# A change to a kernel

A Trainium2 kernel in raw Bass. Each change is traced through the code before it is run; then its result is given, and at the end why.

## The inputs

From the reference program:

~~~python
kernel_name = 'mk_dlrm_tower_d1_rec_r8_64d8f0'
~~~

The reference program's inputs, by name, type and shape:

~~~text
dense_ctx: float32 [512, 16]
ids: int32 [512, 39]
tbl_0: float32 [125000, 16]
tbl_1: float32 [1250, 16]
tbl_2: float32 [1000, 16]
tbl_3: float32 [1000, 16]
tbl_4: float32 [1000, 16]
tbl_5: float32 [1250, 16]
tbl_6: float32 [12500, 16]
tbl_7: float32 [1000, 16]
tbl_8: float32 [1250, 16]
tbl_9: float32 [12500, 16]
tbl_10: float32 [1250, 16]
tbl_11: float32 [125000, 16]
tbl_12: float32 [1000, 16]
tbl_13: float32 [1000, 16]
tbl_14: float32 [1000, 16]
tbl_15: float32 [1250, 16]
tbl_16: float32 [1250, 16]
tbl_17: float32 [125000, 16]
tbl_18: float32 [125000, 16]
tbl_19: float32 [125000, 16]
tbl_20: float32 [12500, 16]
tbl_21: float32 [1000, 16]
tbl_22: float32 [125000, 16]
tbl_23: float32 [1250, 16]
tbl_24: float32 [125000, 16]
tbl_25: float32 [125000, 16]
tbl_26: float32 [125000, 16]
tbl_27: float32 [12500, 16]
tbl_28: float32 [12500, 16]
tbl_29: float32 [125000, 16]
tbl_30: float32 [125000, 16]
tbl_31: float32 [1000, 16]
tbl_32: float32 [1000, 16]
tbl_33: float32 [12500, 16]
tbl_34: float32 [125000, 16]
tbl_35: float32 [125000, 16]
tbl_36: float32 [125000, 16]
tbl_37: float32 [1000, 16]
tbl_38: float32 [1250, 16]
W_top1: float32 [272, 512]
b_top1: float32 [512]
W_top2: float32 [512, 256]
b_top2: float32 [256]
W_top3: float32 [256, 1]
L0_rec_w0: float32 [39, 39, 128]
L0_rec_w1: float32 [39, 64, 128]
L0_rec_w2: float32 [39, 64, 128]
L0_rec_b0: float32 [128]
L0_rec_b1: float32 [128]
L0_rec_b2: float32 [128]
~~~

## The kernel

This version passes the check below.

~~~python
from contextlib import ExitStack
import numpy as np
import concourse.bass as bass
from concourse import mybir
F32 = mybir.dt.float32
F32R = mybir.dt.float32r
I32 = mybir.dt.int32
ALU = mybir.AluOpType
ACT = mybir.ActivationFunctionType
AX = mybir.AxisListType
P = 128
BATCH, FIELDS, DIM = 512, 39, 16
VOCABS = [125000, 1250, 1000, 1000, 1000, 1250, 12500, 1000, 1250, 12500, 1250, 125000, 1000, 1000,
          1000, 1250, 1250, 125000, 125000, 125000, 12500, 1000, 125000, 1250, 125000, 125000,
          125000, 12500, 12500, 125000, 125000, 1000, 1000, 12500, 125000, 125000, 125000, 1000, 1250]
LAYER = 128
HALF = LAYER // 2
N = 512
TB = N // DIM
TILES = BATCH // TB
OFFSETS = FIELDS // 2 + 1
OPC = P // FIELDS
ROWS0 = OPC * FIELDS
CHUNKS0 = -(-OFFSETS // OPC)
LAST0 = (OFFSETS - OPC * (CHUNKS0 - 1)) * FIELDS
CHUNKS = -(-FIELDS // 2)
X0_ROWS = FIELDS + OPC * CHUNKS0 - 1
GJ = -(-FIELDS * TB // P)
FULL_GP, REST_GJ = divmod(FIELDS * TB, GJ)
REPEAT_GP = (X0_ROWS - FIELDS) * TB // GJ
assert REPEAT_GP * GJ == (X0_ROWS - FIELDS) * TB
GROUPS0 = [("s", 0, 2), ("p", 4, 2), ("p", 6, 1), ("s", 2, 2)]
GROUPS12 = [("s", 0, 2), ("p", 2, 2), ("s", 4, 2), ("p", 6, 2), ("s", 8, 2), ("s", 10, 2),
            ("s", 12, 2), ("p", 14, 2), ("p", 18, 2), ("s", 16, 2)]
GROUPS = [GROUPS0, GROUPS12, GROUPS12]
QUAD = 4
QUADS = CHUNKS // QUAD
WIDE = 2
def of_kind(kind, layer):
    return [(c, k) for what, c, k in GROUPS[layer] if what == kind]
def up_to(kind, chunks):
    return sum(c + k <= chunks for c, k in of_kind(kind, 1))
def last_kind(q):
    return [kind for kind, c, k in GROUPS[1] if c + k <= QUAD * (q + 1)][-1]
S = [len(of_kind("s", layer)) for layer in range(3)]
PL = [len(of_kind("p", layer)) for layer in range(3)]
S_TILE, P_TILE = sum(S), sum(PL)
SPLIT_RING = 4
PSUM_RING = 2
PLAIN_RING = 5
assert P_TILE % PLAIN_RING == 0
assert 2 * S_TILE % SPLIT_RING == 0 and S_TILE % PSUM_RING == 0
H1, H2 = 512, 256
def build(nc, tables, ids, field_base, w0, w0_mirror, w1, w2, cin_bias, dense, wt1, bt1, wt2, bt2,
          wt3, y):
    x0_dram = nc.dram_tensor("x0_scratch", (TILES, X0_ROWS, N), F32, kind="Internal").ap()
    with ExitStack() as ctx:
        def sb(name, shape, dt=F32):
            return ctx.enter_context(nc.sbuf_tensor(name, shape, dt))
        def sem(name):
            return ctx.enter_context(nc.semaphore(name))
        ids_sb = sb("ids_sb", [P, TILES, GJ], I32)
        base_sb = sb("base_sb", [P, GJ], I32)
        rows_now = sb("rows_now", [P, 2, GJ], I32)
        gathered = sb("gathered", [P, 2, GJ * DIM])
        x0_pairs = sb("x0_pairs", [P, CHUNKS, N])
        x0_shifted = sb("x0_shifted", [P, CHUNKS0, N])
        x0_thrice = sb("x0_thrice", [P, N])
        xk_sb = sb("xk_sb", [P, 2, N])
        direct01 = sb("direct01", [P, N])
        direct2 = sb("direct2", [P, N])
        plain = sb("plain", [P, PLAIN_RING, WIDE, N])
        prod_hi = sb("prod_hi", [P, SPLIT_RING, WIDE, N], F32R)
        prod_lo = sb("prod_lo", [P, SPLIT_RING, WIDE, N], F32R)
        w_sb = [sb("w0_sb", [P, CHUNKS0, LAYER]), sb("w1_sb", [P, CHUNKS, LAYER]), sb("w2_sb", [P, CHUNKS, LAYER])]
        w0m_sb = sb("w0m_sb", [P, CHUNKS0, LAYER])
        w_hi = [sb(f"w{i}_hi", [P, S[i], WIDE, LAYER], F32R) for i in range(3)]
        w_lo = [sb(f"w{i}_lo", [P, S[i], WIDE, LAYER], F32R) for i in range(3)]
        bias = sb("bias", [P, 3])
        logits = sb("logits", [P, 2, BATCH])
        dense_sb = sb("dense_sb", [DIM, BATCH])
        wt1_sb = sb("wt1_sb", [P, 2, H1])
        wt1d_sb = sb("wt1d_sb", [DIM, H1])
        wt2_sb = sb("wt2_sb", [P, H1 // P, H2])
        wt3_sb = sb("wt3_sb", [P, H2 // P])
        bt1_sb = sb("bt1_sb", [P, H1 // P])
        bt2_sb = sb("bt2_sb", [P, H2 // P])
        y_sb = sb("y_sb", [1, BATCH])
        acc = [ctx.enter_context(nc.psum_tensor(f"acc{i}", [P, N], F32)) for i in range(2)]
        xk_ps = [ctx.enter_context(nc.psum_tensor(f"xk_ps{i}", [P, N], F32)) for i in range(2)]
        split = ctx.enter_context(nc.psum_tensor("split", [P, PSUM_RING, WIDE, N], F32))
        h1 = plain[:, 0:2].rearrange("p a b n -> p (a b) n")
        h2 = plain[:, 2]
        acc_h1 = split[:, :].rearrange("p a b n -> p (a b) n")
        acc_h2 = acc
        acc_y = xk_ps[0]
        ids_loaded = sem("ids_loaded")
        w0_loaded, w1_loaded, w2_loaded = sem("w0_loaded"), sem("w1_loaded"), sem("w2_loaded")
        bias_loaded, mlp_loaded = sem("bias_loaded"), sem("mlp_loaded")
        row_numbers = sem("row_numbers")
        rows_in = [sem(f"rows_in{i}") for i in range(2)]
        x0_stored = [sem(f"x0_stored{i}") for i in range(2)]
        shifted_in = sem("shifted_in")
        quad_in = [sem(f"quad_in{q}") for q in range(QUADS)]
        w0_added = sem("w0_added")
        w_rounded = sem("w_rounded")
        w_split = sem("w_split")
        split_ready, hi_ready, lo_ready, split_used = (
            sem("split_ready"), sem("hi_ready"), sem("lo_ready"), sem("split_used"))
        plain_ready, plain_used = sem("plain_ready"), sem("plain_used")
        acc_read = [sem(f"acc{i}_read") for i in range(3)]
        xk_in_psum = [sem(f"xk{i}_in_psum") for i in range(3)]
        xk_in_sbuf = [None, sem("xk1_in_sbuf"), sem("xk2_in_sbuf")]
        direct01_free, direct2_free = sem("direct01_free"), sem("direct2_free")
        h1_ready, h1_relu, h2_ready, h2_relu = sem("h1_ready"), sem("h1_relu"), sem("h2_ready"), sem("h2_relu")
        y_ready, y_copied, y_stored = sem("y_ready"), sem("y_copied"), sem("y_stored")
        def at(eng, t, per_tile, start=0):
            return start + per_tile * t if isinstance(t, int) else eng.snap(t * per_tile + start)
        def all_tiles(eng, tile):
            tile(0, 0)
            with eng.Fori(0, (TILES - 2) // 2) as turn:
                for i in (1, 2):
                    tile(eng.snap(turn * 2 + i), i % 2)
            tile(TILES - 1, (TILES - 1) % 2)
        def is_last(t):
            return isinstance(t, int) and t == TILES - 1
        def rows_of(layer):
            return ROWS0 if layer == 0 else P
        def over_chunks(xk, k):
            return xk.rearrange("p (o n) -> p o n", o=1).to_broadcast([xk.shape[0], k, N])
        def split_buffer(g, parity):
            return (S[0] + g + parity * S_TILE) % SPLIT_RING
        def psum_buffer(g):
            return (S[0] + g) % PSUM_RING
        def plain_buffer(g):
            return (PL[0] + g) % PLAIN_RING
        SHIFTED_INC = 16 * (OPC + 1)
        QUAD_INC = 16 * 2
        STORED_INC = 16 * 3
        block = ctx.enter_context(nc.Block())
        @block.sync
        def _(sp):
            sp.dma_start(ids_sb[:, :, :], ids.rearrange("t (p j) -> p t j", j=GJ)).then_inc(ids_loaded, 16)
            sp.dma_start(base_sb[:, :], field_base).then_inc(ids_loaded, 16)
            def load_shifted(t):
                a = x0_dram[t, 0]
                sp.dma_start(x0_thrice[0:ROWS0, :],
                             bass.AP(tensor=a.tensor, offset=a.offset, ap=[[0, OPC], [N, FIELDS], [1, N]])
                             ).then_inc(shifted_in, 16)
                for o in range(OPC):
                    sp.dma_start(x0_shifted[o * FIELDS:(o + 1) * FIELDS, :, :],
                                 bass.AP(tensor=a.tensor, offset=a.offset + o * N,
                                         ap=[[N, FIELDS], [OPC * N, CHUNKS0], [1, N]])
                                 ).then_inc(shifted_in, 16)
            def store(t, odd, half):
                sp.wait_ge(rows_in[odd], at(sp, half, 16 * GJ, 16 * GJ))
                a = x0_dram[t, 0]
                m = GJ * DIM
                for first, parts, width, to in ((0, FULL_GP, m, 0), (FULL_GP, 1, REST_GJ * DIM, FULL_GP * m),
                                                (0, REPEAT_GP, m, FIELDS * N)):
                    sp.dma_start(bass.AP(tensor=a.tensor, offset=a.offset + to, ap=[[m, parts], [1, width]]),
                                 gathered[first:first + parts, odd, 0:width]).then_inc(x0_stored[odd], 16)
            def load_quad(t, q):
                c = QUAD * q
                a = x0_dram[t, 0]
                for i in range(2):
                    sp.dma_start(x0_pairs[i * HALF:(i + 1) * HALF, c:c + QUAD, :],
                                 bass.AP(tensor=a.tensor, offset=a.offset + (2 * c + i) * N,
                                         ap=[[0, HALF], [2 * N, QUAD], [1, N]])
                                 ).then_inc(quad_in[q], 16)
            store(0, 0, 0)
            sp.wait_ge(x0_stored[0], STORED_INC)
            load_shifted(0)
            for q in range(QUADS):
                load_quad(0, q)
            store(1, 1, 0)
            sp.wait_ge(split_used, S[0])
            sp.wait_ge(x0_stored[1], STORED_INC)
            load_shifted(1)
            def next_quads(t, after_next=None, turn=None, odd=None):
                s, p = at(sp, t, S_TILE, S[0]), at(sp, t, P_TILE, PL[0])
                following = at(sp, t, 1, 1)
                if after_next is not None:
                    sp.wait_ge(x0_stored[odd], at(sp, turn, STORED_INC, 2 * STORED_INC))
                    sp.wait_ge(split_used, s + (S[1] + S[0]))
                    load_shifted(after_next)
                for q in range(QUADS):
                    if last_kind(q) == "s":
                        sp.wait_ge(split_used, s + (S[1] + S[0] + up_to("s", QUAD * (q + 1))))
                    else:
                        sp.wait_ge(plain_used, p + (PL[1] + PL[0] + up_to("p", QUAD * (q + 1))))
                    load_quad(following, q)
            with sp.Fori(0, (TILES - 2) // 2) as turn:
                for i in range(2):
                    after_next = sp.snap(turn * 2 + (i + 2))
                    store(after_next, i, sp.snap(turn + 1))
                    next_quads(sp.snap(turn * 2 + i), after_next, turn, i)
            next_quads(TILES - 2)
        @block.gpsimd
        def _(pool):
            pool.wait_ge(ids_loaded, 32)
            def number_rows(t, odd):
                pool.tensor_tensor(rows_now[:, odd, :],
                                   ids_sb[:, t, :] if isinstance(t, int) else
                                   ids_sb[:, bass.ds(t, 1), :].rearrange("p o j -> p (o j)"),
                                   base_sb[:, :], ALU.add).then_inc(row_numbers, 1)
                pool.wait_ge(row_numbers, 1)
            def gather(odd, j):
                pool.indirect_dma_start(
                    gathered[:, odd, j * DIM:(j + 1) * DIM], None, tables,
                    bass.IndirectOffsetOnAxis(ap=rows_now[:, odd, j:j + 1], axis=0)
                ).then_inc(rows_in[odd], 16)
            def multiply(layer, i, g, parity):
                c, k = of_kind("p", layer)[i]
                rows = rows_of(layer)
                x0 = x0_shifted if layer == 0 else x0_pairs
                xk = x0_thrice[0:rows, :] if layer == 0 else xk_sb[:, parity, :]
                nc.gpsimd.tensor_tensor(plain[0:rows, plain_buffer(g), 0:k, :], x0[0:rows, c:c + k, :],
                                        over_chunks(xk, k), ALU.mult).then_inc(plain_ready, 1)
            for t in range(2):
                number_rows(t, t)
                pool.sem_clear(row_numbers)
                for j in range(GJ):
                    gather(t, j)
            pool.wait_ge(shifted_in, SHIFTED_INC)
            for i in range(PL[0]):
                multiply(0, i, i - PL[0], 0)
            def tile(t, parity, half):
                p = at(pool, t, P_TILE, PL[0])
                quads = at(pool, t, QUAD_INC, QUAD_INC)
                shifted = at(pool, t, SHIFTED_INC, 2 * SHIFTED_INC)
                first = isinstance(t, int) and t == 0
                ahead = [] if isinstance(t, int) and t + 3 >= TILES else [2, 3] if first else [3]
                stored = at(pool, half, STORED_INC, STORED_INC * (1 + parity))
                gathers = [(a, j) for a in ahead for j in range(GJ)]
                steps = [(1, i) for i in range(PL[1])]
                if not is_last(t):
                    steps += [(0, i) for i in range(PL[0])]
                steps += [(2, i) for i in range(PL[2])]
                for n, (layer, i) in enumerate(steps):
                    if layer and not i:
                        pool.wait_ge(xk_in_sbuf[layer], t + 1)
                    if layer == 1:
                        pool.wait_ge(quad_in[of_kind("p", 1)[i][0] // QUAD], quads)
                    if layer == 0 and not i:
                        pool.wait_ge(shifted_in, shifted)
                    if not (isinstance(p, int) and p + n < PLAIN_RING):
                        pool.wait_ge(plain_used, p + (n + 1 - PLAIN_RING))
                    multiply(layer, i, n, parity)
                    for a, j in gathers[len(gathers) * n // len(steps):len(gathers) * (n + 1) // len(steps)]:
                        odd = (parity + a) % 2
                        if not j:
                            pool.wait_ge(x0_stored[odd], stored)
                            number_rows(at(pool, t, 1, a), odd)
                            pool.sem_clear(row_numbers)
                        gather(odd, j)
            tile(0, 0, 0)
            with pool.Fori(0, (TILES - 4) // 2) as turn:
                for i in (1, 2):
                    tile(pool.snap(turn * 2 + i), i % 2, pool.snap(turn + i // 2))
            for t in range(TILES - 3, TILES):
                tile(t, t % 2, t // 2)
        @block.scalar
        def _(act):
            def load(out, source, loaded):
                act.dma_start(out, source).then_inc(loaded, 16)
            def load_weights(layer, w, loaded):
                whole = (CHUNKS - 1) * P
                load(w_sb[layer][:, 0:CHUNKS - 1, :], w[0:whole, :].rearrange("(c p) s -> p c s", p=P), loaded)
                load(w_sb[layer][0:HALF, CHUNKS - 1, :], w[whole:, :], loaded)
            load(w_sb[0][0:ROWS0, :, :], w0.rearrange("(c p) s -> p c s", p=ROWS0), w0_loaded)
            load(w0m_sb[0:ROWS0, :, :], w0_mirror.rearrange("(c p) s -> p c s", p=ROWS0), w0_loaded)
            load(bias[:, :], cin_bias, bias_loaded)
            load_weights(1, w1, w1_loaded)
            def round_weights(layer):
                rows = rows_of(layer)
                for i, (c, k) in enumerate(of_kind("s", layer)):
                    last = nc.scalar.copy(w_hi[layer][0:rows, i, 0:k, :], w_sb[layer][0:rows, c:c + k, :])
                last.then_inc(w_rounded, 1)
            act.wait_ge(w0_added, 1)
            round_weights(0)
            act.wait_ge(w1_loaded, 32)
            round_weights(1)
            act.wait_ge(bias_loaded, 16)
            def round_group(layer, i, s, g, parity):
                rows, k = rows_of(layer), of_kind("s", layer)[i][1]
                buf = split_buffer(g, parity)
                act.wait_ge(split_ready, s + (g + 1))
                if not (isinstance(s, int) and s + g < SPLIT_RING):
                    act.wait_ge(split_used, s + (g + 1 - SPLIT_RING))
                nc.scalar.copy(prod_hi[0:rows, buf, 0:k, :],
                               split[0:rows, psum_buffer(g), 0:k, :]).then_inc(hi_ready, 1)
            lower, upper = slice(0, HALF), slice(HALF, P)
            def relu(out, acc_in, layer, rows):
                return nc.scalar.activation(out, acc_in, ACT.Relu, bias=bias[rows, layer:layer + 1])
            def evacuate(layer, t, parity, used):
                direct, feeding = (lower, upper) if layer == 0 else (upper, lower)
                z = acc[parity]
                act.wait_ge(split_used, used)
                relu(xk_sb[lower, parity, :], z[feeding, :], layer, feeding)
                relu(xk_sb[upper, parity, :], z[feeding, :], layer, feeding).then_inc(xk_in_sbuf[layer + 1], 1)
                act.wait_ge(xk_in_sbuf[layer + 1], t + 1)
                nc.scalar.copy(xk_ps[parity][:, :], xk_sb[:, parity, :]).then_inc(xk_in_psum[layer + 1], 1)
                if layer == 0:
                    act.wait_ge(direct01_free, t + 1)
                relu(direct01[direct, :], z[direct, :], layer, direct).then_inc(acc_read[layer], 1)
            def evacuate2(t, parity, used):
                act.wait_ge(split_used, used)
                act.wait_ge(direct2_free, t + 1)
                relu(direct2[:, :], acc[parity][:, :], 2, slice(0, P)).then_inc(acc_read[2], 1)
            def x0_to_psum(parity, loads):
                act.wait_ge(shifted_in, loads)
                nc.scalar.copy(xk_ps[parity][0:ROWS0, :], x0_thrice[0:ROWS0, :]).then_inc(xk_in_psum[0], 1)
            x0_to_psum(0, SHIFTED_INC)
            for i in range(S[0]):
                round_group(0, i, S[0], i - S[0], 0)
            load_weights(2, w2, w2_loaded)
            for out, source in ((dense_sb[:, :], dense), (wt1d_sb[:, :], wt1[2 * P:, :]),
                                (wt1_sb[:, :, :], wt1[0:2 * P, :].rearrange("(c p) n -> p c n", p=P)),
                                (wt2_sb[:, :, :], wt2.rearrange("(c p) n -> p c n", p=P)),
                                (wt3_sb[:, :], wt3), (bt1_sb[:, :], bt1), (bt2_sb[:, :], bt2)):
                load(out, source, mlp_loaded)
            evacuate(0, 0, 0, S[0])
            def tile(t, parity):
                s = at(act, t, S_TILE, S[0])
                shifted = at(act, t, SHIFTED_INC, 2 * SHIFTED_INC)
                before = (t - 1) if isinstance(t, int) else act.snap(t - 1)
                for i in range(S[1]):
                    round_group(1, i, s, i, parity)
                    if i == 1 and not (isinstance(t, int) and t == 0):
                        evacuate2(before, 1 - parity, s)
                    if i == S[1] - 2 and not is_last(t):
                        x0_to_psum(1 - parity, shifted)
                    if i == 2 and isinstance(t, int) and t == 0:
                        act.wait_ge(w2_loaded, 32)
                        round_weights(2)
                g = S[1]
                if not is_last(t):
                    for i in range(S[0]):
                        round_group(0, i, s, g + i, parity)
                    g += S[0]
                evacuate(1, t, parity, s + S[1])
                for i in range(S[2]):
                    round_group(2, i, s, g + i, parity)
                    if i == 1 and not is_last(t):
                        evacuate(0, t + 1 if isinstance(t, int) else act.snap(t + 1), 1 - parity,
                                 s + (S[1] + S[0]))
            all_tiles(act, tile)
            evacuate2(TILES - 1, (TILES - 1) % 2, S_TILE * TILES)
            act.wait_ge(mlp_loaded, 16 * 7)
            for m in range(H1 // P):
                act.wait_ge(h1_ready, m + 1)
                nc.scalar.activation(h1[:, m, :], acc_h1[:, m, :], ACT.Relu, bias=bt1_sb[:, m:m + 1]).then_inc(h1_relu, 1)
            for m in range(H2 // P):
                act.wait_ge(h2_ready, m + 1)
                nc.scalar.activation(h2[:, m, :], acc_h2[m][:, :], ACT.Relu, bias=bt2_sb[:, m:m + 1]).then_inc(h2_relu, 1)
            act.wait_ge(y_ready, 1)
            nc.scalar.copy(y_sb[:, :], acc_y[0:1, :]).then_inc(y_copied, 1)
            act.wait_ge(y_copied, 1)
            act.dma_start(y, y_sb[:, :]).then_inc(y_stored, 16)
            act.wait_ge(y_stored, 16)
        @block.vector
        def _(dve):
            dve.sem_inc(direct01_free, 1)
            dve.sem_inc(direct2_free, 1)
            dve.wait_ge(w0_loaded, 32)
            nc.vector.tensor_tensor(w_sb[0][0:ROWS0], w_sb[0][0:ROWS0], w0m_sb[0:ROWS0], ALU.add).then_inc(w0_added, 1)
            dve.wait_ge(w0_added, 1)
            def split_weights(layer):
                rows = rows_of(layer)
                dve.wait_ge(w_rounded, layer + 1)
                for i, (c, k) in enumerate(of_kind("s", layer)):
                    last = nc.vector.tensor_tensor(w_lo[layer][0:rows, i, 0:k, :], w_sb[layer][0:rows, c:c + k, :],
                                                   w_hi[layer][0:rows, i, 0:k, :].bitcast(F32), ALU.subtract)
                last.then_inc(w_split, 1)
            def multiply(layer, i, s, g, parity):
                c, k = of_kind("s", layer)[i]
                rows = rows_of(layer)
                x0 = x0_shifted if layer == 0 else x0_pairs
                if not (isinstance(s, int) and s + g < PSUM_RING):
                    dve.wait_ge(lo_ready, s + (g + 1 - PSUM_RING))
                nc.vector.tensor_tensor(split[0:rows, psum_buffer(g), 0:k, :], x0[0:rows, c:c + k, :],
                                        over_chunks(xk_ps[parity][0:rows, :], k), ALU.mult).then_inc(split_ready, 1)
            def rest(layer, i, s, g, parity):
                k = of_kind("s", layer)[i][1]
                rows = rows_of(layer)
                buf = split_buffer(g, parity)
                dve.wait_ge(hi_ready, s + (g + 1))
                nc.vector.tensor_tensor(prod_lo[0:rows, buf, 0:k, :], split[0:rows, psum_buffer(g), 0:k, :],
                                        prod_hi[0:rows, buf, 0:k, :].bitcast(F32),
                                        ALU.subtract).then_inc(lo_ready, 1)
            def sum_over_d(which, direct, t, ready, count, free):
                dve.wait_ge(ready, count)
                columns = slice(t * TB, (t + 1) * TB) if isinstance(t, int) else bass.ds(t * TB, TB)
                nc.vector.tensor_reduce(logits[:, which, columns],
                                        direct[:, :].rearrange("p (b d) -> p b d", d=DIM),
                                        AX.X, ALU.add).then_inc(free, 1)
            split_weights(0)
            dve.wait_ge(xk_in_psum[0], 1)
            for i in range(S[0]):
                multiply(0, i, S[0], i - S[0], 0)
            split_weights(1)
            for i in range(S[0]):
                rest(0, i, S[0], i - S[0], 0)
            def tile(t, parity):
                s = at(dve, t, S_TILE, S[0])
                quads = at(dve, t, QUAD_INC, QUAD_INC)
                first = isinstance(t, int) and t == 0
                dve.wait_ge(xk_in_psum[1], t + 1)
                for i in range(S[1]):
                    dve.wait_ge(quad_in[of_kind("s", 1)[i][0] // QUAD], quads)
                    multiply(1, i, s, i, parity)
                    if i:
                        rest(1, i - 1, s, i - 1, parity)
                    elif not first:
                        rest(2, S[2] - 1, s, -1, parity)
                    if i == 2 and not first:
                        sum_over_d(1, direct2, t - 1 if isinstance(t, int) else dve.snap(t - 1),
                                   acc_read[2], t, direct2_free)
                    if i == 3 and first:
                        split_weights(2)
                g = S[1]
                if not is_last(t):
                    dve.wait_ge(xk_in_psum[0], t + 2)
                    multiply(0, 0, s, g, 1 - parity)
                    rest(1, S[1] - 1, s, g - 1, parity)
                    for i in range(1, S[0]):
                        multiply(0, i, s, g + i, 1 - parity)
                        rest(0, i - 1, s, g + i - 1, parity)
                    rest(0, S[0] - 1, s, g + S[0] - 1, parity)
                    g += S[0]
                else:
                    rest(1, S[1] - 1, s, g - 1, parity)
                dve.wait_ge(xk_in_psum[2], t + 1)
                for i in range(S[2]):
                    multiply(2, i, s, g + i, parity)
                    if i:
                        rest(2, i - 1, s, g + i - 1, parity)
                    else:
                        sum_over_d(0, direct01, t, acc_read[1], t + 1, direct01_free)
            all_tiles(dve, tile)
            last = TILES - 1
            rest(2, S[2] - 1, S[0] + S_TILE * last, S[1] + S[2] - 1, last % 2)
            sum_over_d(1, direct2, last, acc_read[2], TILES, direct2_free)
        @block.tensor
        def _(pe):
            def contract(layer, parity, s, s_before, p, p_before, z_parity):
                i = {"s": 0, "p": 0}
                out = acc[z_parity][:, :]
                full = rows_of(layer)
                chunks, least = (CHUNKS0, LAST0) if layer == 0 else (CHUNKS, HALF)
                start = True
                for n, (kind, c, k) in enumerate(GROUPS[layer]):
                    g = i[kind]
                    i[kind] += 1
                    if kind == "p":
                        slot = plain_buffer(p_before + g)
                        pe.wait_ge(plain_ready, p + (p_before + g + 1))
                        for j in range(k):
                            rows = least if c + j == chunks - 1 else full
                            last = nc.tensor.matmul(out, w_sb[layer][0:rows, c + j, :], plain[0:rows, slot, j, :],
                                                    start=start, stop=False)
                            start = False
                        last.then_inc(plain_used, 1)
                    else:
                        buf = split_buffer(s_before + g, parity)
                        pe.wait_ge(hi_ready, s + (s_before + g + 1))
                        for j in range(k):
                            for w in (w_lo, w_hi):
                                nc.tensor.matmul(out, w[layer][0:full, g, j, :], prod_hi[0:full, buf, j, :],
                                                 start=start, stop=False)
                                start = False
                        pe.wait_ge(lo_ready, s + (s_before + g + 1))
                        for j in range(k):
                            last = nc.tensor.matmul(out, w_hi[layer][0:full, g, j, :], prod_lo[0:full, buf, j, :],
                                                    start=False, stop=(n == len(GROUPS[layer]) - 1 and j == k - 1))
                        last.then_inc(split_used, 1)
            pe.wait_ge(w_split, 1)
            contract(0, 0, S[0], -S[0], PL[0], -PL[0], 0)
            def tile(t, parity):
                s, p = at(pe, t, S_TILE, S[0]), at(pe, t, P_TILE, PL[0])
                first = isinstance(t, int) and t == 0
                if first:
                    pe.wait_ge(w_split, 2)
                pe.wait_ge(acc_read[0], t + 1)
                contract(1, parity, s, 0, p, 0, parity)
                s_before, p_before = S[1], PL[1]
                if not is_last(t):
                    if not first:
                        pe.wait_ge(acc_read[2], t)
                    contract(0, parity, s, s_before, p, p_before, 1 - parity)
                    s_before, p_before = s_before + S[0], p_before + PL[0]
                if first:
                    pe.wait_ge(w_split, 3)
                pe.wait_ge(acc_read[1], t + 1)
                contract(2, parity, s, s_before, p, p_before, parity)
            all_tiles(pe, tile)
            pe.wait_ge(mlp_loaded, 16 * 7)
            pe.wait_ge(direct01_free, TILES + 1)
            pe.wait_ge(direct2_free, TILES + 1)
            for m in range(H1 // P):
                cols = slice(m * P, (m + 1) * P)
                for c in range(2):
                    nc.tensor.matmul(acc_h1[:, m, :], wt1_sb[:, c, cols], logits[:, c, :], start=(c == 0), stop=False)
                nc.tensor.matmul(acc_h1[:, m, :], wt1d_sb[:, cols], dense_sb[:, :], start=False, stop=True).then_inc(h1_ready, 1)
            for m in range(H2 // P):
                cols = slice(m * P, (m + 1) * P)
                for c in range(H1 // P):
                    if m == 0:
                        pe.wait_ge(h1_relu, c + 1)
                    last = nc.tensor.matmul(acc_h2[m][:, :], wt2_sb[:, c, cols], h1[:, c, :], start=(c == 0),
                                            stop=(c == H1 // P - 1))
                last.then_inc(h2_ready, 1)
            for c in range(H2 // P):
                pe.wait_ge(h2_relu, c + 1)
                last = nc.tensor.matmul(acc_y[0:1, :], wt3_sb[:, c:c + 1], h2[:, c, :], start=(c == 0),
                                        stop=(c == H2 // P - 1))
            last.then_inc(y_ready, 1)
def kernel(**inputs):
    import concourse.bacc as bacc
    from concourse.bass_utils import run_bass_kernel_spmd
    ins = {k: np.asarray(v) for k, v in inputs.items()}
    h = np.arange(FIELDS)
    pad = OPC * CHUNKS0 - OFFSETS
    w0 = ins["L0_rec_w0"]
    w0_rows = np.stack([w0[h, (h + o) % FIELDS] for o in range(OFFSETS)])
    w0_mirror = np.stack([w0[(h + o) % FIELDS, h] for o in range(1, OFFSETS)])
    w0_rows = np.pad(w0_rows, ((0, pad), (0, 0), (0, 0)))
    w0_mirror = np.pad(w0_mirror, ((1, pad), (0, 0), (0, 0)))
    order = np.r_[HALF:LAYER, 0:HALF]
    first_row = np.concatenate([[0], np.cumsum(VOCABS)[:-1]]).astype(np.int32)
    ids = ins["ids"].reshape(TILES, TB, FIELDS).transpose(0, 2, 1)
    arrays = {
        "tables": np.concatenate([ins[f"tbl_{f}"] for f in range(FIELDS)], axis=0),
        "ids": np.concatenate([ids, ids[:, 0:1]], axis=1).reshape(TILES, P * GJ),
        "field_base": np.repeat(np.append(first_row, first_row[0]), TB).reshape(P, GJ),
        "w0": w0_rows.reshape(-1, LAYER)[:, order],
        "w0_mirror": w0_mirror.reshape(-1, LAYER)[:, order],
        "w1": ins["L0_rec_w1"].reshape(-1, LAYER),
        "w2": ins["L0_rec_w2"].reshape(-1, LAYER),
        "cin_bias": np.stack([ins["L0_rec_b0"][order], ins["L0_rec_b1"], ins["L0_rec_b2"]], axis=1),
        "dense": ins["dense_ctx"].T,
        "wt1": ins["W_top1"], "bt1": ins["b_top1"].reshape(-1, P).T,
        "wt2": ins["W_top2"], "bt2": ins["b_top2"].reshape(-1, P).T,
        "wt3": ins["W_top3"].reshape(-1, P).T,
    }
    arrays = {k: np.ascontiguousarray(v) for k, v in arrays.items()}
    nc = bacc.Bacc("TRN2", target_bir_lowering=False, num_devices=1)
    aps = {k: nc.dram_tensor(k, v.shape, mybir.dt.from_np(v.dtype), kind="ExternalInput").ap()
           for k, v in arrays.items()}
    y = nc.dram_tensor("y", (1, BATCH), F32, kind="ExternalOutput").ap()
    build(nc, y=y, **aps)
    result = run_bass_kernel_spmd(nc, [arrays], core_ids=[0])
    return result.results[0]["y"].reshape(BATCH, 1)
~~~

## The check

Each version is built for the chip and then run in the instruction-level simulator with its race detector on. The run must end, and the outputs must be finite and agree with the reference within bounds. A version can fail by a data race, a semaphore race, a deadlock, NaN or inf, wrong values, a read of memory that it has not written, or a refusal by the build. The simulator fills memory that was never written with NaN and refuses most reads of bytes that still belong to an earlier tile. The race detector takes semaphore waits and drains, with what follows from them, as order. Queue order serves between TensorE's matmuls and transposes, except in the row-tile case below; on another engine it does not order a compute instruction's write after an earlier compute instruction's read, whatever the distance. It also counts as data races, when nothing orders them, two engines on one PSUM bank and 32-partition quadrant, reads included; two matmuls from different row tiles of one tiling mode into one bank and quadrant; and two Pool instructions in which different Q7 cores both read or both write the same 16 partitions, the cores being counted from each operand's start partition. A wait on an engine's compute instruction covers its earlier compute instructions. Most reads of SBUF or PSUM bytes last written under another tensor's name are refused, padding included.

## Change 1, to the kernel above

~~~diff
--- before.py
+++ after.py
@@ -63,7 +63,7 @@
         base_sb = sb("base_sb", [P, GJ], I32)
         rows_now = sb("rows_now", [P, 2, GJ], I32)
         gathered = sb("gathered", [P, 2, GJ * DIM])
-        x0_pairs = sb("x0_pairs", [P, CHUNKS, N])
+        x0_pairs = sb("x0_pairs", [P, 2, CHUNKS, N])
         x0_shifted = sb("x0_shifted", [P, CHUNKS0, N])
         x0_thrice = sb("x0_thrice", [P, N])
         xk_sb = sb("xk_sb", [P, 2, N])
@@ -72,16 +72,20 @@
         plain = sb("plain", [P, PLAIN_RING, WIDE, N])
         prod_hi = sb("prod_hi", [P, SPLIT_RING, WIDE, N], F32R)
         prod_lo = sb("prod_lo", [P, SPLIT_RING, WIDE, N], F32R)
-        w_sb = [sb("w0_sb", [P, CHUNKS0, LAYER]), sb("w1_sb", [P, CHUNKS, LAYER]), sb("w2_sb", [P, CHUNKS, LAYER])]
-        w0m_sb = sb("w0m_sb", [P, CHUNKS0, LAYER])
+        staging = x0_pairs[:, 1].rearrange("p c (q s) -> p (c q) s", s=LAYER)
+        w_sb = [staging[:, 0:CHUNKS0, :], staging[:, CHUNKS0:CHUNKS0 + CHUNKS, :],
+                staging[:, CHUNKS0 + CHUNKS:CHUNKS0 + 2 * CHUNKS, :]]
+        w0m_sb = staging[:, CHUNKS0 + 2 * CHUNKS:2 * CHUNKS0 + 2 * CHUNKS, :]
+        w_plain = [sb(f"w{i}_plain", [P, PL[i], WIDE, LAYER]) for i in range(3)]
         w_hi = [sb(f"w{i}_hi", [P, S[i], WIDE, LAYER], F32R) for i in range(3)]
         w_lo = [sb(f"w{i}_lo", [P, S[i], WIDE, LAYER], F32R) for i in range(3)]
         bias = sb("bias", [P, 3])
         logits = sb("logits", [P, 2, BATCH])
-        dense_sb = sb("dense_sb", [DIM, BATCH])
-        wt1_sb = sb("wt1_sb", [P, 2, H1])
-        wt1d_sb = sb("wt1d_sb", [DIM, H1])
-        wt2_sb = sb("wt2_sb", [P, H1 // P, H2])
+        late = x0_shifted[:, :, :].rearrange("p c n -> p (c n)")
+        wt1_sb = late[:, 0:2 * H1].rearrange("p (c n) -> p c n", n=H1)
+        wt2_sb = late[:, 2 * H1:2 * H1 + H1 // P * H2].rearrange("p (c n) -> p c n", n=H2)
+        wt1d_sb = late[0:DIM, 4 * H1:5 * H1]
+        dense_sb = late[0:DIM, 5 * H1:5 * H1 + BATCH]
         wt3_sb = sb("wt3_sb", [P, H2 // P])
         bt1_sb = sb("bt1_sb", [P, H1 // P])
         bt2_sb = sb("bt2_sb", [P, H2 // P])
@@ -101,7 +105,7 @@
         rows_in = [sem(f"rows_in{i}") for i in range(2)]
         x0_stored = [sem(f"x0_stored{i}") for i in range(2)]
         shifted_in = sem("shifted_in")
-        quad_in = [sem(f"quad_in{q}") for q in range(QUADS)]
+        quad_in = [[sem(f"quad_in{parity}{q}") for q in range(QUADS)] for parity in range(2)]
         w0_added = sem("w0_added")
         w_rounded = sem("w_rounded")
         w_split = sem("w_split")
@@ -117,11 +121,11 @@
         def at(eng, t, per_tile, start=0):
             return start + per_tile * t if isinstance(t, int) else eng.snap(t * per_tile + start)
         def all_tiles(eng, tile):
-            tile(0, 0)
+            tile(0, 0, 0)
             with eng.Fori(0, (TILES - 2) // 2) as turn:
                 for i in (1, 2):
-                    tile(eng.snap(turn * 2 + i), i % 2)
-            tile(TILES - 1, (TILES - 1) % 2)
+                    tile(eng.snap(turn * 2 + i), i % 2, eng.snap(turn + i // 2))
+            tile(TILES - 1, (TILES - 1) % 2, (TILES - 1) // 2)
         def is_last(t):
             return isinstance(t, int) and t == TILES - 1
         def rows_of(layer):
@@ -160,42 +164,38 @@
                                                 (0, REPEAT_GP, m, FIELDS * N)):
                     sp.dma_start(bass.AP(tensor=a.tensor, offset=a.offset + to, ap=[[m, parts], [1, width]]),
                                  gathered[first:first + parts, odd, 0:width]).then_inc(x0_stored[odd], 16)
-            def load_quad(t, q):
+            def load_quad(t, parity, q):
                 c = QUAD * q
                 a = x0_dram[t, 0]
                 for i in range(2):
-                    sp.dma_start(x0_pairs[i * HALF:(i + 1) * HALF, c:c + QUAD, :],
+                    sp.dma_start(x0_pairs[i * HALF:(i + 1) * HALF, parity, c:c + QUAD, :],
                                  bass.AP(tensor=a.tensor, offset=a.offset + (2 * c + i) * N,
                                          ap=[[0, HALF], [2 * N, QUAD], [1, N]])
-                                 ).then_inc(quad_in[q], 16)
+                                 ).then_inc(quad_in[parity][q], 16)
             store(0, 0, 0)
             sp.wait_ge(x0_stored[0], STORED_INC)
             load_shifted(0)
             for q in range(QUADS):
-                load_quad(0, q)
+                load_quad(0, 0, q)
             store(1, 1, 0)
             sp.wait_ge(split_used, S[0])
             sp.wait_ge(x0_stored[1], STORED_INC)
             load_shifted(1)
-            def next_quads(t, after_next=None, turn=None, odd=None):
-                s, p = at(sp, t, S_TILE, S[0]), at(sp, t, P_TILE, PL[0])
-                following = at(sp, t, 1, 1)
-                if after_next is not None:
-                    sp.wait_ge(x0_stored[odd], at(sp, turn, STORED_INC, 2 * STORED_INC))
+            with sp.Fori(0, (TILES - 2) // 2) as turn:
+                for i in range(2):
+                    t, following, after_next = (sp.snap(turn * 2 + (i + n)) for n in range(3))
+                    s = at(sp, t, S_TILE, S[0])
+                    sp.wait_ge(split_used, s)
+                    for q in range(QUADS - 1):
+                        load_quad(following, 1 - i, q)
+                    store(after_next, i, sp.snap(turn + 1))
+                    sp.wait_ge(x0_stored[i], at(sp, turn, STORED_INC, 2 * STORED_INC))
+                    load_quad(following, 1 - i, QUADS - 1)
                     sp.wait_ge(split_used, s + (S[1] + S[0]))
                     load_shifted(after_next)
-                for q in range(QUADS):
-                    if last_kind(q) == "s":
-                        sp.wait_ge(split_used, s + (S[1] + S[0] + up_to("s", QUAD * (q + 1))))
-                    else:
-                        sp.wait_ge(plain_used, p + (PL[1] + PL[0] + up_to("p", QUAD * (q + 1))))
-                    load_quad(following, q)
-            with sp.Fori(0, (TILES - 2) // 2) as turn:
-                for i in range(2):
-                    after_next = sp.snap(turn * 2 + (i + 2))
-                    store(after_next, i, sp.snap(turn + 1))
-                    next_quads(sp.snap(turn * 2 + i), after_next, turn, i)
-            next_quads(TILES - 2)
+            sp.wait_ge(split_used, S[0] + S_TILE * (TILES - 2))
+            for q in range(QUADS):
+                load_quad(TILES - 1, (TILES - 1) % 2, q)
         @block.gpsimd
         def _(pool):
             pool.wait_ge(ids_loaded, 32)
@@ -213,7 +213,7 @@
             def multiply(layer, i, g, parity):
                 c, k = of_kind("p", layer)[i]
                 rows = rows_of(layer)
-                x0 = x0_shifted if layer == 0 else x0_pairs
+                x0 = x0_shifted if layer == 0 else x0_pairs[:, parity]
                 xk = x0_thrice[0:rows, :] if layer == 0 else xk_sb[:, parity, :]
                 nc.gpsimd.tensor_tensor(plain[0:rows, plain_buffer(g), 0:k, :], x0[0:rows, c:c + k, :],
                                         over_chunks(xk, k), ALU.mult).then_inc(plain_ready, 1)
@@ -227,7 +227,7 @@
                 multiply(0, i, i - PL[0], 0)
             def tile(t, parity, half):
                 p = at(pool, t, P_TILE, PL[0])
-                quads = at(pool, t, QUAD_INC, QUAD_INC)
+                quads = at(pool, half, QUAD_INC, QUAD_INC)
                 shifted = at(pool, t, SHIFTED_INC, 2 * SHIFTED_INC)
                 first = isinstance(t, int) and t == 0
                 ahead = [] if isinstance(t, int) and t + 3 >= TILES else [2, 3] if first else [3]
@@ -241,7 +241,7 @@
                     if layer and not i:
                         pool.wait_ge(xk_in_sbuf[layer], t + 1)
                     if layer == 1:
-                        pool.wait_ge(quad_in[of_kind("p", 1)[i][0] // QUAD], quads)
+                        pool.wait_ge(quad_in[parity][of_kind("p", 1)[i][0] // QUAD], quads)
                     if layer == 0 and not i:
                         pool.wait_ge(shifted_in, shifted)
                     if not (isinstance(p, int) and p + n < PLAIN_RING):
@@ -274,6 +274,10 @@
             load_weights(1, w1, w1_loaded)
             def round_weights(layer):
                 rows = rows_of(layer)
+                for i, (c, k) in enumerate(of_kind("p", layer) if layer else ()):
+                    for j in range(k):
+                        r = HALF if c + j == CHUNKS - 1 else P
+                        nc.scalar.copy(w_plain[layer][0:r, i, j, :], w_sb[layer][0:r, c + j, :])
                 for i, (c, k) in enumerate(of_kind("s", layer)):
                     last = nc.scalar.copy(w_hi[layer][0:rows, i, 0:k, :], w_sb[layer][0:rows, c:c + k, :])
                 last.then_inc(w_rounded, 1)
@@ -315,16 +319,17 @@
             for i in range(S[0]):
                 round_group(0, i, S[0], i - S[0], 0)
             load_weights(2, w2, w2_loaded)
-            for out, source in ((dense_sb[:, :], dense), (wt1d_sb[:, :], wt1[2 * P:, :]),
-                                (wt1_sb[:, :, :], wt1[0:2 * P, :].rearrange("(c p) n -> p c n", p=P)),
-                                (wt2_sb[:, :, :], wt2.rearrange("(c p) n -> p c n", p=P)),
-                                (wt3_sb[:, :], wt3), (bt1_sb[:, :], bt1), (bt2_sb[:, :], bt2)):
-                load(out, source, mlp_loaded)
             evacuate(0, 0, 0, S[0])
-            def tile(t, parity):
+            def tile(t, parity, half):
                 s = at(act, t, S_TILE, S[0])
                 shifted = at(act, t, SHIFTED_INC, 2 * SHIFTED_INC)
                 before = (t - 1) if isinstance(t, int) else act.snap(t - 1)
+                if is_last(t):
+                    for out, source in ((dense_sb, dense), (wt1d_sb, wt1[2 * P:, :]),
+                                        (wt1_sb, wt1[0:2 * P, :].rearrange("(c p) n -> p c n", p=P)),
+                                        (wt2_sb, wt2.rearrange("(c p) n -> p c n", p=P)),
+                                        (wt3_sb[:, :], wt3), (bt1_sb[:, :], bt1), (bt2_sb[:, :], bt2)):
+                        load(out, source, mlp_loaded)
                 for i in range(S[1]):
                     round_group(1, i, s, i, parity)
                     if i == 1 and not (isinstance(t, int) and t == 0):
@@ -364,7 +369,11 @@
             dve.sem_inc(direct01_free, 1)
             dve.sem_inc(direct2_free, 1)
             dve.wait_ge(w0_loaded, 32)
-            nc.vector.tensor_tensor(w_sb[0][0:ROWS0], w_sb[0][0:ROWS0], w0m_sb[0:ROWS0], ALU.add).then_inc(w0_added, 1)
+            for kind in "ps":
+                for i, (c, k) in enumerate(of_kind(kind, 0)):
+                    out = w_plain[0][0:ROWS0, i, 0:k, :] if kind == "p" else w_sb[0][0:ROWS0, c:c + k, :]
+                    last = nc.vector.tensor_tensor(out, w_sb[0][0:ROWS0, c:c + k, :], w0m_sb[0:ROWS0, c:c + k, :], ALU.add)
+            last.then_inc(w0_added, 1)
             dve.wait_ge(w0_added, 1)
             def split_weights(layer):
                 rows = rows_of(layer)
@@ -376,7 +385,7 @@
             def multiply(layer, i, s, g, parity):
                 c, k = of_kind("s", layer)[i]
                 rows = rows_of(layer)
-                x0 = x0_shifted if layer == 0 else x0_pairs
+                x0 = x0_shifted if layer == 0 else x0_pairs[:, parity]
                 if not (isinstance(s, int) and s + g < PSUM_RING):
                     dve.wait_ge(lo_ready, s + (g + 1 - PSUM_RING))
                 nc.vector.tensor_tensor(split[0:rows, psum_buffer(g), 0:k, :], x0[0:rows, c:c + k, :],
@@ -402,13 +411,13 @@
             split_weights(1)
             for i in range(S[0]):
                 rest(0, i, S[0], i - S[0], 0)
-            def tile(t, parity):
+            def tile(t, parity, half):
                 s = at(dve, t, S_TILE, S[0])
-                quads = at(dve, t, QUAD_INC, QUAD_INC)
+                quads = at(dve, half, QUAD_INC, QUAD_INC)
                 first = isinstance(t, int) and t == 0
                 dve.wait_ge(xk_in_psum[1], t + 1)
                 for i in range(S[1]):
-                    dve.wait_ge(quad_in[of_kind("s", 1)[i][0] // QUAD], quads)
+                    dve.wait_ge(quad_in[parity][of_kind("s", 1)[i][0] // QUAD], quads)
                     multiply(1, i, s, i, parity)
                     if i:
                         rest(1, i - 1, s, i - 1, parity)
@@ -458,7 +467,7 @@
                         pe.wait_ge(plain_ready, p + (p_before + g + 1))
                         for j in range(k):
                             rows = least if c + j == chunks - 1 else full
-                            last = nc.tensor.matmul(out, w_sb[layer][0:rows, c + j, :], plain[0:rows, slot, j, :],
+                            last = nc.tensor.matmul(out, w_plain[layer][0:rows, g, j, :], plain[0:rows, slot, j, :],
                                                     start=start, stop=False)
                             start = False
                         last.then_inc(plain_used, 1)
@@ -477,7 +486,7 @@
                         last.then_inc(split_used, 1)
             pe.wait_ge(w_split, 1)
             contract(0, 0, S[0], -S[0], PL[0], -PL[0], 0)
-            def tile(t, parity):
+            def tile(t, parity, half):
                 s, p = at(pe, t, S_TILE, S[0]), at(pe, t, P_TILE, PL[0])
                 first = isinstance(t, int) and t == 0
                 if first:
@@ -502,7 +511,7 @@
                 cols = slice(m * P, (m + 1) * P)
                 for c in range(2):
                     nc.tensor.matmul(acc_h1[:, m, :], wt1_sb[:, c, cols], logits[:, c, :], start=(c == 0), stop=False)
-                nc.tensor.matmul(acc_h1[:, m, :], wt1d_sb[:, cols], dense_sb[:, :], start=False, stop=True).then_inc(h1_ready, 1)
+                nc.tensor.matmul(acc_h1[:, m, :], wt1d_sb[:, cols], dense_sb, start=False, stop=True).then_inc(h1_ready, 1)
             for m in range(H2 // P):
                 cols = slice(m * P, (m + 1) * P)
                 for c in range(H1 // P):
~~~

### Trace

**Step 1. The hunks, in order.**
- `x0_pairs` becomes `[P, 2, CHUNKS, N]`, one half per tile parity.
- `staging` views half 1 as 128-column chunks. `w_sb[0..2]` and `w0m_sb` become slices of it. `w_plain` is new.
- `late` views `x0_shifted`. `wt1_sb`, `wt2_sb`, `wt1d_sb` and `dense_sb` move into it.
- `quad_in` becomes `[parity][q]`. `all_tiles` passes `half`.
- SP: `load_quad` takes a parity. `next_quads` goes, with its per-quad waits on `split_used` and `plain_used`; a single `split_used >= s` replaces them.
- Pool and DVE read `x0_pairs[:, parity]` and wait for `quad_in[parity]` at a count from `half`.
- ACT copies plain weights to `w_plain` in `round_weights`. The MLP loads move to the last tile.
- DVE splits the `w0` addition by group.
- PE reads `w_plain` and `dense_sb`.

**Step 2. Numbers.** TB = 32, TILES = 16, OFFSETS = 20, OPC = 3, ROWS0 = 117, CHUNKS0 = 7, CHUNKS = 20, QUADS = 5, GJ = 10. S = [2, 6, 6], so S_TILE = 14. PL = [2, 4, 4], so P_TILE = 10.

**Step 3. Space.** Bytes per partition:
- `x0_pairs` 81920, `x0_shifted` 14336, `x0_thrice` 2048, `xk_sb` 4096: 102400.
- The two direct buffers 4096, `plain` 20480, the two product rings 32768: 159744.
- `w_plain` 10240, `w_hi` and `w_lo` 28672, `logits` 4096, `y_sb` 2048: 204800.
- Ids, bases, row numbers and `gathered` 2040, small vectors 44: 206884.

The Trainium skill's SBUF page leaves about 208 KiB, which is 212992. About 6 KiB remain, so it fits.

**Step 4. Staging layout.** Half 1 holds 20 × 512 = 10240 columns, or 80 chunks of 128. `w_sb[0]` takes chunks 0..6, `w_sb[1]` 7..26, `w_sb[2]` 27..46 and `w0m_sb` 47..53. All are in bounds. Four staging chunks make one `c` of `x0_pairs`, so `w_sb[2]` occupies c 6 (its last chunk) through c 11 (its first three). The tensor name is one, so no foreign-name read arises.

**Step 5. When is half 1 first overwritten by x0?** SP, before the loop: `load_quad(0, 0, q)` uses half 0. Then `store(1, 1, 0)`, `sp.wait_ge(split_used, S[0])` with value 2, and `load_shifted(1)`. Loop trip turn = 0, i = 0: t = 0, following = 1, after_next = 2, s = 2 + 14·0 = 2. `sp.wait_ge(split_used, s)` asks for 2, already met. Then `load_quad(following, 1 - i, q)` for q = 0, 1, 2 writes half 1, c 0..11, partitions 0..127. That covers staging chunks 0..47: `w0`, `w1`, all of `w2` and the first `w0m` chunk.

**Step 6. Are w0, w0m and w1 finished by `split_used` = 2?** The second increment comes from `contract(0, 0, ...)`, which waits for `lo_ready` 2. DVE raises that in `rest`, after `split_weights(1)` in its queue. `split_weights(1)` waits for `w_rounded` 2, which ACT raises after its `w_plain[1]` and `w_hi[1]` copies. The `w0` addition precedes all of this. The DVE reads of `w1` precede `rest`, and the wait on `lo_ready` covers earlier DVE instructions. These three regions are therefore released.

**Step 7. Is w2 finished by then?** ACT issues `load_weights(2, w2, w2_loaded)` after its two `round_group(0, ...)` calls. Those need `split_ready` 2 only, and the DMA's completion is waited for only in ACT's tile 0: `if i == 2 and ... t == 0: act.wait_ge(w2_loaded, 32); round_weights(2)`. DVE reads `w_sb[2]` in `split_weights(2)` at `i == 3` of tile 0. Both come after layer-1 groups of tile 0 have started, where `split_used` moves beyond 2.

`split_used` = 2 depends on `hi_ready` 2 and `lo_ready` 2, both raised without any wait on `w2_loaded`. The other SP waits before the loop are `rows_in[1]`, `x0_stored[0]` and `x0_stored[1]`, which concern gathers and stores. None descends from `w2_loaded`, `w_rounded` 3 or `w_split` 3.

So the SP write of c 6..11 in half 1 and the ACT-issued DMA writing `w2` there are unordered, as are the SP write and the later reads by `round_weights(2)` and `split_weights(2)`. Could the DMA queues order them? The Trainium skill's DMA page says that nothing orders DMAs across the engines, and that only a completion semaphore gives order. It does not close. PE's `w_split` 3 wait comes after `split_used` = 2, so it does not guard these SP writes.

The old code gave `w_sb[2]` its own tensor, so this access pair is new. A later x0 write also destroys `w2` before rounding, which would give wrong values as well.

**Step 8. Later trips of the ring.** Trip t = 1: s = 16, target half 0, last used by tile 0. `split_used` 16 follows tile 0's final layer-2 contract, whose preceding plain groups the PE consumed after `plain_ready`. Both Pool and DVE readers are covered. Counts: tile 1 has half 0 and waits for 32; tile 2 has half 1 and waits for 64 on parity 0. They match. After the loop the wait is 2 + 196 = 198 = end of tile 13, and tile 15's parity is 1, last read by tile 13. That holds.

**Step 9. Could a deadlock come earlier?** In trip 0 `store(2, 0, 1)` needs `rows_in[0]` = 320, supplied by Pool in tile 0, which needs `quad_in[0]` 32 and `x0_stored` 48. Both are already issued. Quad 4 of tile 1 then follows. Tile 0 does not need tile 1's quads. No cycle is seen.

**Step 10. `w_plain` and its readers.** `w_plain[0]` is written by DVE before `w0_added`; PE waits for `w_split` 1. `w_plain[1]` precedes `w_rounded` 2, then `w_split` 2. The last chunk is copied for 64 rows and the matmul uses `least` = 64. Nothing unwritten is read.

**Step 11. `late`.** The largest end is 5·512 + 512 = 3072 of 3584 columns. At ACT's tile 15, `evacuate(0, 15, ...)` has already waited for the layer-0 contract, hence for Pool's and DVE's `x0_shifted` reads. PE waits for 112 = 7 × 16. It is ordered.

**Step 12. Weighing.** The forecast is a data race: SP's `load_quad(1, 1, q)` for q = 1 and 2, released at `split_used` = 2, against the load and reads of `w2` in staging. It is present on every schedule because no semaphore chain links them, and it is met in the first trip. Wrong values would be a consequence and rank below it.

Verdict before the run: it fails with a data race (chance of passing: 4 in 100).

### Result

The version failed with a data race.

~~~text
RaceCondition: Single-core race (core 0)
WRITE(x0_pairs) without proper synchronization with prior op READ(x0_pairs) which is Activation instruction #34, but this WRITE is only synchronized with Activation instructions through #24. The current op is SDMA packets on HWDGE queue of SP (qSPDynamicHW) engines 0,1,2,3,4,5,6,7,8,9,10,11,12,13,14,15 (#28 on engine 0).
Prior Instruction I-793 : ACT TensorCopy wait:S[w2_loaded]>=32 out=[dt.float32@w2_plain_set:[[1024, 128], [1, 128]]] in=[dt.float32@x0_pairs_set+13952:[[20480, 128], [1, 128]]] 
Current Instruction I-111 :  SP DMACopy out=[dt.float32@x0_pairs_set+12288:[[20480, 64], [512, 4], [1, 512]], R64[SP_bcreg0_lo:SP_bcreg0_hi]] in=[dt.float32@x0_scratch_set:R[SP_tmp_109][[0, 64], [1024, 4], [1, 512]], R64[SP_bcreg0_lo:SP_bcreg0_hi]] queue=qSPDynamicHW mode=Copy oob_is_err=True cce_op=AluOpType.bypass single_packet=False ant_dge_precooked=False  update:S[quad_in11]+=16
~~~

## Trying a fix

Step 7 found this fault. I-111 is `load_quad(1, 1, 1)` (`quad_in11`), writing from half-1 offset 12288. Offset 13952 is staging chunk 29, `w2` chunk 2, which I-793 copies after `w2_loaded`. SP must await `w_split` 3, which covers the load and both engines' reads.

~~~diff
--- before.py
+++ after.py
@@ -182,4 +182,5 @@
             sp.wait_ge(x0_stored[1], STORED_INC)
             load_shifted(1)
+            sp.wait_ge(w_split, 3)
             with sp.Fori(0, (TILES - 2) // 2) as turn:
                 for i in range(2):
~~~

`w_split` 3 follows DVE's last `w2` read and `w_rounded` 3, hence ACT's reads and the completed load, so every half-1 write is ordered after staging. The risk is deadlock. Tile 0 reaches `split_weights(2)` with its own quads, already issued, and `split_used` 2, so it needs nothing SP issues later. Space and counts are unchanged. A second hidden fault in the later ring or in `late` remains possible, but its counts hold. Chance of passing: 90 in 100.

The patched version passed the check.

The pass bears out the cause and shows no second fault under this check; the patched version was not run on a chip. The wait cures the fault. It also holds back quads 0 and 3 of tile 1, whose staging chunks 0 to 15 and 48 to 63 hold no w2, and the store of tile 2 and quad 4 of tile 1 behind them, so their overlap with early tile 0 is given up. In the cause, 12288 counts from the start of `x0_pairs`, not of half 1.

## Why change 1 failed

A buffer that other engines load and read may be refilled only after a wait, or a drain with what follows from it, that descends from the load and every read of what it stages; a count reached by work that is not itself ordered after them implies nothing about them. Before the change w2 had a tensor of its own, `w2_sb`.

A chip is exposed too. The code lets SP issue the quads while w2 is still being loaded or waiting to be rounded, and the DMA page gives order only through completion semaphores. x0 can then replace w2, or the w2 load can replace x0 (not run).

The trace in hindsight. The deciding step is 7, whose conclusion holds.

Step 5 is false in "for q = 0, 1, 2 writes half 1, c 0..11" and in "chunks 0..47 ... the first `w0m` chunk". `range(QUADS - 1)` with QUADS = 5 gives q = 0 to 3, so c 0 to 15, chunks 0 to 63 and all of `w0m_sb` (47 to 53). Step 6's order still releases all of `w0m_sb`.

Step 7's list "`rows_in[1]`, `x0_stored[0]` and `x0_stored[1]`" leaves out `rows_in[0]`, waited on in `store(0, 0, 0)`; it does not descend from w2 either.

The patched version's pass settles, for this check, the doubts on space, deadlock, `late` and the later trips.

To carry over. When staging data moves into a buffer half that a DMA later refills, check that the refill's wait follows the last read of every staged tensor, including one loaded and converted later than the others.
